# A change to a kernel

A Trainium2 kernel in Tile. Each change is traced through the code before it is run; then its result is given, and at the end why.

## The kernel

This version passes the check below. Parts that the changes do not touch are left out, as marked.

~~~python
from contextlib import ExitStack
import concourse.bass as bass
import concourse.tile as tile
from concourse import mybir
from concourse._compat import with_exitstack
# ... lines 6 to 11 stand in the diff
P = 128
HEADS = 16
HD = 64
EMB = 128
INNER = HEADS * HD
NC = INNER // P
DH = 341
FCH = [(0, 128), (128, 128), (256, 85)]
W = 32
NW = P // W
EPS = 1e-5
NEG = -1e30
LAG_PV = 2
LAG_T = 3
NVEC = 9
@with_exitstack
def body(ctx: ExitStack, tc: tile.TileContext, a, out: bass.AP):
    nc = tc.nc
    x = a["x"]
    B, S, _ = x.shape
    L = a["wqkv"].shape[0]
# ... lines 33 to 39 stand in the diff
    vp = stage1.enter_context(tc.tile_pool(name="vp", bufs=8))
    atp = stage1.enter_context(tc.tile_pool(name="atp", bufs=9))
    psum = stage1.enter_context(tc.tile_pool(name="psum", bufs=2, space=bass.MemoryType.PSUM))
    def pst(tag, bufs=2):
        return psum.tile([P, 512], F32, tag=tag, name=f"ps_{tag}", bufs=bufs)
    def tmpt(n=S):
        return tmp.tile([P, n], F32, tag="tmp", name="tmp_t")
    mm = nc.tensor.matmul
    ident = const.tile([P, P], F32, tag="ident", name="ident")
    make_identity(nc, ident)
    avg = const.tile([P, P], F32, tag="avg", name="avg")
    nc.vector.memset(avg, 1.0 / EMB)
    hsel = const.tile([P, 2], F32, tag="hsel", name="hsel")
    nc.vector.memset(hsel, 0.0)
    nc.vector.memset(hsel[0:HD, 0:1], 1.0)
    nc.vector.memset(hsel[HD:P, 1:2], 1.0)
    tabs = const.tile([P, NT, 4, HD], F32, tag="tabs", name="tabs")
    band = const.tile([P, 2, 2 * W], BF16, tag="band", name="band")
    ident16 = const.tile([P, P], BF16, tag="ident16", name="ident16")
# ... lines 59 to 73 stand in the diff
        xc = tmpt()
        nc.vector.tensor_tensor(xc, inT, mean[:, :S], ALU.subtract)
        sq = tmpt()
        nc.scalar.activation(sq, xc, AF.Square)
        var = pst("proj")
        for t in range(NT):
            mm(var[:, t : t + 1], lhsT=sq[:, t * P : (t + 1) * P], rhs=avg[:, 0:1], start=True, stop=True)
        rs = small.tile([P, NT], F32, tag="rs", name="rs")
        nc.vector.tensor_scalar(rs, var[:, 0:NT], EPS, None, ALU.add)
        nc.scalar.activation(rs, rs, AF.Sqrt)
        nc.vector.reciprocal(rs, rs)
        bc = pst("proj")
        for t in range(NT):
            nc.tensor.transpose(bc[:, t * P : (t + 1) * P], rs[:, t : t + 1].to_broadcast([P, P]), ident)
        nc.vector.tensor_tensor(outT, xc, bc[:, :S], ALU.mult)
        if g is not None:
            nc.vector.tensor_scalar(outT, outT, g, b, ALU.mult, ALU.add)
    def v_tile(xT_cols, wv, rows):
        vt = vp.tile([P, HEADS, HD + 1], F32, tag="v", name="v_t")
        nc.gpsimd.memset(vt[0:rows, :, HD : HD + 1], 1.0)
        for j in range(2):
            pv = pst("proj")
            mm(pv[0:rows, :], lhsT=xT_cols, rhs=wv[:, j * 512 : (j + 1) * 512], start=True, stop=True)
            dst = vt[0:rows, j * 8 : (j + 1) * 8, 0:HD]
            src = pv[0:rows, :].rearrange("p (h d) -> p h d", d=HD)
            if j == 0:
                nc.scalar.copy(dst, src)
            else:
                nc.vector.tensor_copy(dst, src)
        return vt
    def normalise(o):
        ov = o[:, 0 : 2 * (HD + 1)].rearrange("p (h d) -> p h d", d=HD + 1)
        rden = small.tile([P, 2, 1], F32, tag="rden", name="rden")
        nc.vector.reciprocal(rden, ov[:, :, HD : HD + 1])
        on = small.tile([P, 2, HD], F32, tag="on", name="on")
        nc.vector.tensor_tensor(on, ov[:, :, 0:HD], rden.to_broadcast([P, 2, HD]), ALU.mult)
        return on
    def attention(softmax, pv, side, first=()):
        items = [(c, t) for c in range(NC) for t in range(NT)]
        n = len(items)
        probs, ons, attnT = {}, {}, []
        at = None
        done = 0
        for k in range(n + LAG_T):
            if k < n:
                probs[k] = softmax(*items[k])
            if k < len(first):
                first[k]()
            while done < len(side) and done * n < (k + 1) * len(side):
                side[done]()
                done += 1
            if 0 <= k - LAG_PV < n:
                ons[k - LAG_PV] = normalise(pv(*items[k - LAG_PV], probs.pop(k - LAG_PV)))
            if k >= LAG_T:
                c, t = items[k - LAG_T]
                if t == 0:
                    at = pst("at", 1)
                nc.tensor.transpose(
                    at[:, t * P : (t + 1) * P], ons.pop(k - LAG_T).rearrange("p h d -> p (h d)"), ident
                )
                if t == NT - 1:
                    ac = atp.tile([P, S], F32, tag="attnT", name="attnT")
                    nc.vector.tensor_copy(ac, at[:, :S])
                    attnT.append(ac)
        return attnT
    def project_out(attnT, wo_):
        y = pst("proj")
        for c in range(NC):
            mm(y[:, :S], lhsT=wo_[:, c, :], rhs=attnT[c], start=(c == 0), stop=(c == NC - 1))
        return y
    with tc.tile_pool(name="s1", bufs=1) as s1, tc.tile_pool(name="s1r", bufs=3) as s1r:
        wq = s1.tile([P, INNER], F32, tag="wq", name="wq")
        wk = s1.tile([P, INNER], F32, tag="wk", name="wk")
        wv = s1.tile([P, INNER], F32, tag="wv", name="wv")
        wr = s1.tile([P, NC, EMB], F32, tag="wr", name="wr")
        emask = s1.tile([P, NT, S], F32, tag="emask", name="emask")
        xr = [s1.tile([P, NT, EMB], F32, tag=f"xr{b}", name=f"xr{b}") for b in range(B)]
        for b in range(B):
            nc.sync.dma_start(out=xr[b], in_=x[b].rearrange("(t p) e -> p t e", p=P))
        for t_, n_ in ((wv, "wv"), (wq, "wq"), (wk, "wk")):
            nc.scalar.dma_start(out=t_, in_=a[n_])
        nc.sync.dma_start(out=emask, in_=a["emask"])
        nc.sync.dma_start(out=wr, in_=a["wr"].rearrange("(c p) e -> p c e", p=P))
        nc.sync.dma_start(out=vecs, in_=a["vecs"])
        nc.sync.dma_start(out=band, in_=a["band"])
        nc.sync.dma_start(out=ident16, in_=a["ident16"])
        nc.sync.dma_start(out=tabs, in_=a["tabs"])
        x0T, xnT = [], []
        for b in range(B):
            xp = pst("pt")
            for t in range(NT):
                nc.tensor.transpose(xp[:, t * P : (t + 1) * P], xr[b][:, t, :], ident)
            xt = s1.tile([P, S], F32, tag=f"x0T{b}", name=f"x0T{b}")
            nc.scalar.copy(xt, xp[:, :S])
            x0T.append(xt)
        for b in range(B):
            xn = s1.tile([P, S], F32, tag=f"xnT{b}", name=f"xnT{b}")
            layernorm(x0T[b], xn)
            xnT.append(xn)
        def s1_v(b):
            return [v_tile(xnT[b][:, t * P : (t + 1) * P], wv, P) for t in range(NT)]
        def s1_qk(b, c):
            cols = slice(c * P, (c + 1) * P)
            qp = pst("proj")
            mm(qp[:, :S], lhsT=wq[:, cols], rhs=xnT[b], start=True, stop=True)
            qT = s1r.tile([P, S], F32, tag="qT", name="qT")
            nc.scalar.activation(qT, qp[:, :S], AF.Copy, scale=0.125)
            kp = pst("proj")
            mm(kp[:, :S], lhsT=wk[:, cols], rhs=xnT[b], start=True, stop=True)
            kT = s1r.tile([P, S], F32, tag="kT", name="kT")
            nc.scalar.copy(kT, kp[:, :S])
            return qT, kT
        ready = {0: (s1_v(0), {0: s1_qk(0, 0)})}
        for b in range(B):
            vts, qk = ready.pop(b)
            def softmax(c, t, qk=qk):
                qT, kT = qk[c]
                pr = s1r.tile([P, 2, S], F32, tag="pr", name="pr")
                nm = small.tile([P, 2], F32, tag="nm", name="nm")
                for h in range(2):
                    rows = slice(h * HD, (h + 1) * HD)
                    sc = pst("sc")
                    mm(sc[:, :S], lhsT=qT[rows, t * P : (t + 1) * P], rhs=kT[rows, :], start=True, stop=True)
                    nc.vector.tensor_reduce(nm[:, h : h + 1], sc[:, :S], AX.X, ALU.max, negate=True)
                    nc.scalar.activation(pr[:, h, :], sc[:, :S], AF.Exp, bias=nm[:, h : h + 1])
                return pr
            def pv(c, t, pr, vts=vts):
                o = pst("o", 1)
                pts = []
                for h in range(2):
                    pt = pst("pt")
                    for kt in range(NT):
                        nc.tensor.transpose(pt[:, kt * P : (kt + 1) * P], pr[:, h, kt * P : (kt + 1) * P], ident)
                    ptm = s1r.tile([P, S], F32, tag="ptm", name="ptm")
                    nc.vector.tensor_tensor(ptm, pt[:, :S], emask[:, t, :], ALU.mult)
                    pts.append(ptm)
                for h in range(2):
                    for kt in range(NT):
                        mm(
                            o[:, h * (HD + 1) : (h + 1) * (HD + 1)],
                            lhsT=pts[h][:, kt * P : (kt + 1) * P],
                            rhs=vts[kt][:, 2 * c + h, :],
                            start=(kt == 0),
                            stop=(kt == NT - 1),
                        )
                return o
            def step_qk(b_, c_, into):
                into[c_] = s1_qk(b_, c_)
            nothing = lambda: None
            side = []
            for c in range(1, NC):
                side += [lambda c=c, b=b, qk=qk: step_qk(b, c, qk)] + [nothing] * (NT - 1)
            if b + 1 < B:
                nxt = {}
                def step_next(b=b, nxt=nxt):
                    ready[b + 1] = (s1_v(b + 1), nxt)
                    step_qk(b + 1, 0, nxt)
                side += [step_next]
            side += [nothing] * (NC * NT - len(side))
            attnT = attention(softmax, pv, side)
# ... lines 234 to 287 stand in the diff
            scales.unsqueeze(1).to_broadcast([P, NT, 4 * HD]),
# ... lines 289 to 384 stand in the diff
                    )
# ... lines 386 to 461 stand in the diff
            g = tmpt()
            nc.scalar.activation(g[0:fn, :], gp[0:fn, 0, :], AF.Gelu, bias=vecs[0:fn, i, 6 + f : 7 + f])
            u = tmpt()
# ... lines 465 to 488 stand in the diff
        op = one_t()
        for t in range(NT):
            nc.tensor.transpose(op[:, t * P : (t + 1) * P], fin[:, t * P : (t + 1) * P], ident)
        ot = tmpt()
        nc.scalar.copy(ot, op[:, :S])
        nc.sync.dma_start(
            out=out[b].rearrange("(t p) e -> p t e", p=P),
            in_=ot.rearrange("p (t e) -> p t e", e=EMB),
        )
def _constants(n):
    import ml_dtypes
    import numpy as np
    f = np.float32
    half = np.arange(0, HD, 2, dtype=f)
    inv_freq = (f(1.0) / np.power(f(10000.0), half / f(HD))).astype(f)
    t = np.arange(n, dtype=f)
    freqs = (t[:, None] * inv_freq[None, :]).astype(f)
    base = ((half + f(0.4 * HD)) / f(1.4 * HD)).astype(f)
    power = (t - f(n // 2)) / f(W // 2)
    scale = np.power(base[None, :], power[:, None]).astype(f)
    cos, sin = np.cos(freqs), np.sin(freqs)
    inv = (f(1.0) / scale).astype(f)
    nt = n // P
    def by_token(lo, hi):
        return np.concatenate([lo, hi], 1).astype(f).reshape(nt, P, HD).transpose(1, 0, 2)
    tabs = np.stack(
        [
            by_token(cos * scale, cos * scale) * f(8.0),
            by_token(-sin * scale, sin * scale) * f(8.0),
            by_token(cos * inv, cos * inv),
            by_token(-sin * inv, sin * inv),
        ],
        axis=2,
    )
    q = np.arange(W)[:, None]
    k = np.arange(2 * W)[None, :] - W
    seen = (q >= k) & (q <= k + W)
    other = np.tile(np.where(seen, 0.0, NEG), (P // W, 1))
    first = other.copy()
    first[0:W] = np.where(seen & (k >= 0), 0.0, NEG)
    band = np.stack([first, other], 1).astype(ml_dtypes.bfloat16)
    key = np.arange(P)[:, None, None, None] + P * np.arange(nt)[None, None, :, None]
    qry = P * np.arange(nt)[None, :, None, None] + np.arange(P)[None, None, None, :]
    emask = np.where(key > qry, np.exp(-50.0), 1.0).astype(f).reshape(P, nt, n)
    ident16 = np.eye(P).astype(ml_dtypes.bfloat16)
    return {"tabs": tabs, "band": band, "emask": emask, "ident16": ident16}
def kernel(**inputs):
    import numpy as np
    import concourse.bacc as bacc
    from concourse.bass_utils import run_bass_kernel_spmd
    g = {k: np.asarray(v) for k, v in inputs.items()}
    x = g["L0_attn_x"]
    n_layers = g["L0_ffn_Wqkv"].shape[0]
    vecs = np.zeros((P, n_layers, NVEC), np.float32)
    for j, name in ((0, "L0_ffn_ln_g"), (1, "L0_ffn_ln_b"), (2, "L0_ffn_b2")):
        vecs[:, :, j] = g[name].T
    for half in range(2):
        for c, (f0, fn) in enumerate(FCH):
            vecs[:fn, :, 3 + 3 * half + c] = g["L0_ffn_b1"][:, half * DH + f0 : half * DH + f0 + fn].T
    qs, ks = g["L0_ffn_q_scale"], g["L0_ffn_k_scale"]
    swap = lambda s: np.roll(s, -(HD // 2), axis=1)
    scales = np.concatenate([qs, swap(qs), ks, swap(ks)], 1)
    arrays = {
        "x": x,
        "wq": g["L0_attn_Wq"],
        "wk": g["L0_attn_Wk"],
        "wv": g["L0_attn_Wv"],
        "wr": g["L0_attn_Wr"],
        "wqkv": g["L0_ffn_Wqkv"],
        "wo": g["L0_ffn_Wo"],
        "w1": g["L0_ffn_W1"],
        "w2": g["L0_ffn_W2"],
        "vecs": vecs,
        "scales": scales,
        **_constants(x.shape[1]),
    }
    arrays = {k: np.ascontiguousarray(v) for k, v in arrays.items()}
    nc = bacc.Bacc("TRN2", target_bir_lowering=False, num_devices=1)
    aps = {
        k: nc.dram_tensor(f"in_{k}_dram", v.shape, mybir.dt.from_np(v.dtype), kind="ExternalInput").ap()
# ... lines 569 to 575 left out
~~~

## The check

Each version is built for the chip and then run in the instruction-level simulator with its race detector on. The run must end, and the outputs must be finite and agree with the reference within bounds. A version can fail by a data race, a semaphore race, a deadlock, NaN or inf, wrong values, a read of memory that it has not written, or a refusal by the build. The simulator fills memory that was never written with NaN and refuses most reads of bytes that still belong to an earlier tile. Tile gives a tile its slot at its first write; tiles of one tag take their slots in the order in which the code first writes them, while other ready work may be reordered; a deadlock over slots is found when the kernel is built. The race detector takes semaphore waits and drains, with what follows from them, as order. Queue order serves between TensorE's matmuls and transposes, except in the row-tile case below; on another engine it does not order a compute instruction's write after an earlier compute instruction's read, whatever the distance. It also counts as data races, when nothing orders them, two engines on one PSUM bank and 32-partition quadrant, reads included; two matmuls from different row tiles of one tiling mode into one bank and quadrant; and two Pool instructions in which different Q7 cores both read or both write the same 16 partitions, the cores being counted from each operand's start partition. A wait on an engine's compute instruction covers its earlier compute instructions. Most reads of SBUF or PSUM bytes last written under another tensor's name are refused, padding included.

## Change 1, to the kernel above

~~~diff
--- before.py
+++ after.py
@@ -6,6 +6,7 @@
 from concourse.masks import make_identity
 F32 = mybir.dt.float32
 BF16 = mybir.dt.bfloat16
+I32 = mybir.dt.int32
 AF = mybir.ActivationFunctionType
 ALU = mybir.AluOpType
 AX = mybir.AxisListType
@@ -33,7 +34,7 @@
     NT = S // P
     const = ctx.enter_context(tc.tile_pool(name="const", bufs=1))
     res = ctx.enter_context(tc.tile_pool(name="res", bufs=1))
-    wts = ctx.enter_context(tc.tile_pool(name="wts", bufs=2))
+    wts = ctx.enter_context(tc.tile_pool(name="wts", bufs=1))
     tmp = ctx.enter_context(tc.tile_pool(name="tmp", bufs=7))
     small = ctx.enter_context(tc.tile_pool(name="small", bufs=4))
     stage1 = ExitStack()
@@ -59,15 +60,7 @@
     vecs = const.tile([P, L, NVEC], F32, tag="vecs", name="vecs")
     x1T = [res.tile([P, S], F32, tag=f"x1T{b}", name=f"x1T{b}") for b in range(B)]
     def new_xT():
-        return res.tile([P, S], F32, tag="xT", name="xT", bufs=B + 1)
-    def load_attn_weights(i):
-        w = wts.tile([P, 3 * INNER], F32, tag="wqkv", name=f"wqkv{i}")
-        for j in range(3):
-            nc.sync.dma_start(
-                out=w[:, j * INNER : (j + 1) * INNER],
-                in_=a["wqkv"][i, :, j * INNER : (j + 1) * INNER],
-            )
-        return w
+        return res.tile([P, S], F32, tag="xT", name="xT", bufs=B + 2)
     def layernorm(inT, outT, g=None, b=None):
         mean = pst("proj")
         mm(mean[:, :S], lhsT=avg, rhs=inT, start=True, stop=True)
@@ -234,54 +227,52 @@
             y = project_out(attnT, wr)
             nc.vector.tensor_tensor(x1T[b], y[:, :S], x0T[b], ALU.add)
     stage1.close()
-    s2 = ctx.enter_context(tc.tile_pool(name="s2", bufs=2))
-    wts2 = ctx.enter_context(tc.tile_pool(name="wts2", bufs=2))
+    s2 = ctx.enter_context(tc.tile_pool(name="s2", bufs=1))
     ps = ctx.enter_context(tc.tile_pool(name="ps2", bufs=1, space=bass.MemoryType.PSUM))
-    def load_other_weights(i):
-        o = wts2.tile([P, NC, EMB], F32, tag="wo", name=f"wo{i}")
+    def load_part(i, j):
+        w = wts.tile([P, INNER], F32, tag=f"w{j}", name=f"w{j}_{i}")
+        nc.sync.dma_start(out=w, in_=a["wqkv"][i, :, j * INNER : (j + 1) * INNER])
+        return w
+    def load_wo(i):
+        o = wts.tile([P, NC, EMB], F32, tag="wo", name=f"wo{i}")
         nc.sync.dma_start(out=o, in_=a["wo"][i].rearrange("(c p) e -> p c e", p=P))
-        w1 = wts2.tile([P, 2 * DH], F32, tag="w1", name=f"w1_{i}")
+        return o
+    def load_ffn(i):
+        w1 = wts.tile([P, 2 * DH], F32, tag="w1", name=f"w1_{i}")
         nc.sync.dma_start(out=w1, in_=a["w1"][i])
-        w2 = wts2.tile([P, len(FCH), EMB], F32, tag="w2", name=f"w2_{i}")
+        w2 = wts.tile([P, len(FCH), EMB], F32, tag="w2", name=f"w2_{i}")
         for f, (f0, fn) in enumerate(FCH):
             nc.sync.dma_start(out=w2[0:fn, f, :], in_=a["w2"][i, f0 : f0 + fn, :])
-        return o, w1, w2
-    def wide(tag, bufs):
-        return ps.tile([P, 2, 512], F32, tag=tag, name=f"ps_{tag}", bufs=bufs)
+        return w1, w2
     def proj_t():
-        return wide("proj", 2)
+        return ps.tile([P, 2, 512], F32, tag="proj", name="ps_proj", bufs=2)
     def att_t():
-        return wide("att", 1)
+        return ps.tile([P, 2, 512], F32, tag="att", name="ps_att", bufs=1)
     def one_t():
         return ps.tile([P, 512], F32, tag="one", name="ps_one", bufs=2)
-    def layernorm_2(inT, outT, g=None, b=None):
-        mean = one_t()
-        mm(mean[:, :S], lhsT=avg, rhs=inT, start=True, stop=True)
-        xc = tmpt()
-        nc.vector.tensor_tensor(xc, inT, mean[:, :S], ALU.subtract)
-        sq = tmpt()
-        nc.scalar.activation(sq, xc, AF.Square)
-        var = one_t()
-        for t in range(NT):
-            mm(var[:, t : t + 1], lhsT=sq[:, t * P : (t + 1) * P], rhs=avg[:, 0:1], start=True, stop=True)
-        rs = small.tile([P, NT], F32, tag="rs", name="rs")
-        nc.vector.tensor_scalar(rs, var[:, 0:NT], EPS, None, ALU.add)
-        nc.scalar.activation(rs, rs, AF.Sqrt)
-        nc.vector.reciprocal(rs, rs)
-        bc = one_t()
-        for t in range(NT):
-            nc.tensor.transpose(bc[:, t * P : (t + 1) * P], rs[:, t : t + 1].to_broadcast([P, P]), ident)
-        nc.vector.tensor_tensor(outT, xc, bc[:, :S], ALU.mult)
-        if g is not None:
-            nc.vector.tensor_scalar(outT, outT, g, b, ALU.mult, ALU.add)
+    def heads(ap):
+        return ap.rearrange("p (h d) -> p h d", d=HD)
+    def flat(pt):
+        return pt.rearrange("p a n -> p (a n)")
+    def rsqrt(v, n):
+        y = small.tile([P, n], F32, tag=f"y{n}", name="y")
+        t = small.tile([P, n], F32, tag=f"yt{n}", name="yt")
+        ti = t.bitcast(I32)
+        nc.vector.tensor_scalar(ti, v.bitcast(I32), 1, None, ALU.logical_shift_right)
+        nc.vector.tensor_scalar(y.bitcast(I32), ti, -1.0, 1597463007.0, ALU.mult, ALU.add)
+        for k in range(3):
+            nc.gpsimd.tensor_tensor(t, y, y, ALU.mult)
+            nc.gpsimd.tensor_tensor(t, t, v, ALU.mult)
+            nc.gpsimd.tensor_scalar(t, t, -0.5, 1.5, ALU.mult, ALU.add)
+            nc.gpsimd.tensor_tensor(y if k < 2 else v, y, t, ALU.mult)
     def shift_into(dst, src):
         nc.gpsimd.memset(dst[HD:P, 0:1], 0.0)
         nc.gpsimd.tensor_copy(dst[0:HD, :], src[0:HD, :])
         nc.gpsimd.tensor_copy(dst[HD:P, 1:S], src[HD:P, 0 : S - 1])
     def layer_tables(i):
-        scales = wts2.tile([P, 4 * HD], F32, tag="scales", name="scales")
+        scales = s2.tile([P, 4 * HD], F32, tag="scales", name="scales")
         nc.sync.dma_start(out=scales, in_=a["scales"][i : i + 1].to_broadcast([P, 4 * HD]))
-        lt = s2.tile([P, NT, 4, HD], F32, tag="lt", name="lt")
+        lt = s2.tile([P, NT, 4, HD], F32, tag="lt", name="lt", bufs=2)
         nc.gpsimd.tensor_tensor(
             lt.rearrange("p t f d -> p t (f d)"),
             tabs.rearrange("p t f d -> p t (f d)"),
@@ -289,96 +280,145 @@
             ALU.mult,
         )
         return lt
-    def heads(ap):
-        return ap.rearrange("p (h d) -> p h d", d=HD)
-    def flat(pt):
-        return pt.rearrange("p a n -> p (a n)")
-    def rotated(i, b, T, xs, w, lt, ss):
-        out = []
-        for j in range(2):
-            p = proj_t()
-            for a in range(2):
-                c0 = j * INNER + a * 512
-                mm(p[:, a, :], lhsT=xs[:, T * P : (T + 1) * P], rhs=w[:, c0 : c0 + 512], start=True, stop=True)
-            pf = flat(p)
-            sq = s2.tile([P, INNER], F32, tag="t1", name="sq", bufs=3)
-            nc.scalar.activation(sq, pf, AF.Square)
-            nc.vector.tensor_reduce(ss[:, j * HEADS : (j + 1) * HEADS], heads(sq), AX.X, ALU.add)
-            t0 = s2.tile([P, INNER], F32, tag="rot", name="rot", bufs=5)
-            nc.vector.tensor_tensor(
-                heads(t0), heads(pf), lt[:, T, 2 * j].unsqueeze(1).to_broadcast([P, HEADS, HD]), ALU.mult
+    class Unit:
+        def __init__(self, i, b, T):
+            self.i, self.b, self.T = i, b, T
+            self.r = [None, None]
+    def layernorm_steps(state, inT, g=None, b=None):
+        def mean():
+            m = one_t()
+            mm(m, lhsT=avg, rhs=inT(), start=True, stop=True)
+            xc = state["xc"] = tmpt()
+            nc.vector.tensor_tensor(xc, inT(), m, ALU.subtract)
+            sq = state["sq"] = tmpt()
+            nc.scalar.activation(sq, xc, AF.Square)
+        def var():
+            v = one_t()
+            for t in range(NT):
+                mm(v[:, t : t + 1], lhsT=state["sq"][:, t * P : (t + 1) * P], rhs=avg[:, 0:1], start=True, stop=True)
+            rs = state["rs"] = small.tile([P, NT], F32, tag="rs", name="rs")
+            nc.vector.tensor_scalar(rs, v[:, 0:NT], EPS, None, ALU.add)
+            rsqrt(rs, NT)
+        def scale():
+            bc = one_t()
+            for t in range(NT):
+                nc.tensor.transpose(
+                    bc[:, t * P : (t + 1) * P], state["rs"][:, t : t + 1].to_broadcast([P, P]), ident
+                )
+            h = state["h"] = s2.tile([P, S], F32, tag="hT", name="hT", bufs=2)
+            nc.vector.tensor_tensor(h, state["xc"], bc, ALU.mult)
+            if g is not None:
+                nc.vector.tensor_scalar(h, h, g, b, ALU.mult, ALU.add)
+        return mean, var, scale
+    def project(u, j):
+        p = proj_t()
+        for c in range(2):
+            mm(
+                p[:, c, :],
+                lhsT=u.xs[:, u.T * P : (u.T + 1) * P],
+                rhs=wpart[j][:, c * 512 : (c + 1) * 512],
+                start=True,
+                stop=True,
             )
-            t1 = s2.tile([P, INNER], F32, tag="t1", name="t1", bufs=3)
-            half = HD // 2
-            nc.vector.tensor_tensor(
-                t1.rearrange("p (h t d) -> p h t d", t=2, d=half),
-                pf.rearrange("p (h t d) -> p h t d", t=2, d=half)[:, :, ::-1, :],
-                lt[:, T, 2 * j + 1]
-                .rearrange("p (t d) -> p t d", t=2)
-                .unsqueeze(1)
-                .to_broadcast([P, HEADS, 2, half]),
-                ALU.mult,
-            )
-            nc.gpsimd.tensor_tensor(t0, t0, t1, ALU.add)
-            out.append(t0)
-        return out
-    def windows_of_v(T, xs, w, vw, vw_next):
-        p = proj_t()
-        for a in range(2):
-            c0 = 2 * INNER + a * 512
-            mm(p[:, a, :], lhsT=xs[:, T * P : (T + 1) * P], rhs=w[:, c0 : c0 + 512], start=True, stop=True)
-        vt = s2.tile([P, 2, NC, HD + 1], F32, tag="vt", name="vt")
+        return flat(p)
+    def square(u, j):
+        u.sq = s2.tile([P, INNER], F32, tag="t1", name="sq", bufs=3)
+        nc.scalar.activation(u.sq, u.p[j], AF.Square)
+    def sum_squares(u, j):
+        if j == 0:
+            u.ss = small.tile([P, 2 * HEADS], F32, tag="ss", name="ss")
+        nc.vector.tensor_reduce(u.ss[:, j * HEADS : (j + 1) * HEADS], heads(u.sq), AX.X, ALU.add)
+    def rotate(u, j):
+        t0 = u.r[j] = s2.tile([P, INNER], F32, tag="rot", name="rot", bufs=6)
+        lt, pf, half = u.lt, u.p[j], HD // 2
+        nc.vector.tensor_tensor(
+            heads(t0), heads(pf), lt[:, u.T, 2 * j].unsqueeze(1).to_broadcast([P, HEADS, HD]), ALU.mult
+        )
+        t1 = u.t1 = s2.tile([P, INNER], F32, tag="t1", name="t1", bufs=3)
+        nc.vector.tensor_tensor(
+            t1.rearrange("p (h t d) -> p h t d", t=2, d=half),
+            pf.rearrange("p (h t d) -> p h t d", t=2, d=half)[:, :, ::-1, :],
+            lt[:, u.T, 2 * j + 1]
+            .rearrange("p (t d) -> p t d", t=2)
+            .unsqueeze(1)
+            .to_broadcast([P, HEADS, 2, half]),
+            ALU.mult,
+        )
+    def add_rotated(u, j):
+        nc.gpsimd.tensor_tensor(u.r[j], u.r[j], u.t1, ALU.add)
+    def inverse_norms(u):
+        nc.vector.tensor_scalar(u.ss, u.ss, 1e-24, None, ALU.max)
+        rsqrt(u.ss, 2 * HEADS)
+    def over_norm(u, j):
+        nc.gpsimd.tensor_tensor(
+            heads(u.r[j]),
+            heads(u.r[j]),
+            u.ss[:, j * HEADS : (j + 1) * HEADS].unsqueeze(2).to_broadcast([P, HEADS, HD]),
+            ALU.mult,
+        )
+    def new_kT():
+        return s2.tile([P, NC, W + P], F32, tag="kT", name="kT", bufs=2)
+    def new_vw():
+        return s2.tile([P, NW, NC, HD + 1], F32, tag="vw", name="vw", bufs=4)
+    def v_windows(u, nxt):
+        vt = s2.tile([P, 2, NC, HD + 1], F32, tag="vt", name="vt", bufs=2)
         nc.gpsimd.memset(vt[:, :, :, HD : HD + 1], 1.0)
-        src = flat(p).rearrange("p (c a d) -> p a c d", a=2, d=HD)
-        for a in range(2):
-            nc.scalar.copy(vt[:, a, :, 0:HD], src[:, a])
+        src = u.p[2].rearrange("p (c a d) -> p a c d", a=2, d=HD)
+        for c in range(2):
+            nc.scalar.copy(vt[:, c, :, 0:HD], src[:, c])
+        if u.T == 0:
+            u.vw = new_vw()
+            for c in range(2):
+                nc.gpsimd.memset(u.vw[c * HD : c * HD + W, 0], 0.0)
+        if nxt is not None:
+            nxt.vw = new_vw()
         for j in range(NW):
             rows = slice(j * W, (j + 1) * W)
-            for a in range(2):
-                nc.sync.dma_start(out=vw[a * HD + W : (a + 1) * HD, j], in_=vt[rows, a])
-                to = vw[a * HD : a * HD + W, j + 1] if j + 1 < NW else None
-                if to is None and vw_next is not None:
-                    to = vw_next[a * HD : a * HD + W, 0]
-                if to is not None:
-                    nc.sync.dma_start(out=to, in_=vt[rows, a])
-    def transposed(r, dst, col0):
+            for c in range(2):
+                nc.sync.dma_start(out=u.vw[c * HD + W : (c + 1) * HD, j], in_=vt[rows, c])
+                if j + 1 < NW:
+                    nc.sync.dma_start(out=u.vw[c * HD : c * HD + W, j + 1], in_=vt[rows, c])
+                elif nxt is not None:
+                    nc.sync.dma_start(out=nxt.vw[c * HD : c * HD + W, 0], in_=vt[rows, c])
+    def transposed(src, g, dst, col0):
+        tp = one_t()
+        for c in range(4):
+            nc.tensor.transpose(
+                tp[:, c * P : (c + 1) * P], src[:, (4 * g + c) * P : (4 * g + c + 1) * P], ident
+            )
+        nc.scalar.copy(dst[:, 4 * g : 4 * g + 4, col0 : col0 + P], tp.rearrange("p (c t) -> p c t", c=4))
+    def transpose_q(u):
+        u.qT = s2.tile([P, NC, P], F32, tag="qT", name="qT", bufs=1)
         for g in range(2):
-            tp = one_t()
-            for c in range(4):
-                nc.tensor.transpose(
-                    tp[:, c * P : (c + 1) * P], r[:, (4 * g + c) * P : (4 * g + c + 1) * P], ident
-                )
-            nc.scalar.copy(dst[:, 4 * g : 4 * g + 4, col0 : col0 + P], tp.rearrange("p (c t) -> p c t", c=4))
-    def attend(T, qr, kr, rn, kT, kT_next, vw, wo_, xt, xn):
-        for j, r in ((0, qr), (1, kr)):
-            nc.gpsimd.tensor_tensor(
-                heads(r),
-                heads(r),
-                rn[:, j * HEADS : (j + 1) * HEADS].unsqueeze(2).to_broadcast([P, HEADS, HD]),
-                ALU.mult,
-            )
-        qT = s2.tile([P, NC, P], F32, tag="T", name="qT", bufs=5)
-        transposed(qr, qT, 0)
-        transposed(kr, kT, W)
-        if kT_next is not None:
-            nc.gpsimd.tensor_copy(kT_next[:, :, 0:W], kT[:, :, P : P + W])
+            transposed(u.r[0], g, u.qT, 0)
+    def transpose_k(u):
+        if u.T == 0:
+            u.kT = new_kT()
+            nc.gpsimd.memset(u.kT[:, :, 0:W], 0.0)
+        for g in range(2):
+            transposed(u.r[1], g, u.kT, W)
+    def carry_k(u, nxt):
+        if nxt is not None:
+            nxt.kT = new_kT()
+            nc.gpsimd.tensor_copy(nxt.kT[:, :, 0:W], u.kT[:, :, P : P + W])
+    def scores(u):
         sc = att_t()
-        for a in range(2):
+        for c in range(2):
             mm(
-                sc[:, a, :],
+                sc[:, c, :],
                 lhsT=ident16,
-                rhs=band[:, min(T, 1)].unsqueeze(1).to_broadcast([P, NC, 2 * W]),
+                rhs=band[:, min(u.T, 1)].unsqueeze(1).to_broadcast([P, NC, 2 * W]),
                 start=True,
                 stop=False,
                 skip_group_check=True,
             )
         for c in range(NC):
             for j in range(NW):
-                for a in range(2):
+                for h in range(2):
                     mm(
-                        sc[j * W : (j + 1) * W, a, c * 2 * W : (c + 1) * 2 * W],
-                        lhsT=qT[a * HD : (a + 1) * HD, c, j * W : (j + 1) * W],
-                        rhs=kT[a * HD : (a + 1) * HD, c, j * W : (j + 2) * W],
+                        sc[j * W : (j + 1) * W, h, c * 2 * W : (c + 1) * 2 * W],
+                        lhsT=u.qT[h * HD : (h + 1) * HD, c, j * W : (j + 1) * W],
+                        rhs=u.kT[h * HD : (h + 1) * HD, c, j * W : (j + 2) * W],
                         start=False,
                         stop=True,
                         skip_group_check=True,
@@ -386,76 +426,69 @@
         s3 = sc.rearrange("p a (c n) -> p a c n", n=2 * W)
         mx = small.tile([P, 2, NC], F32, tag="mx", name="mx")
         nc.vector.tensor_reduce(mx, s3, AX.X, ALU.max)
-        pr = s2.tile([P, NC, 2, 2 * W], F32, tag="pr", name="pr")
-        nc.vector.tensor_tensor(pr.rearrange("p c a n -> p a c n"), s3, mx.unsqueeze(3).to_broadcast([P, 2, NC, 2 * W]), ALU.subtract)
-        prf = pr.rearrange("p c a n -> p (c a n)")
-        nc.scalar.activation(prf, prf, AF.Exp)
-        pT = s2.tile([P, NC, P], F32, tag="T", name="pT", bufs=5)
-        on = s2.tile([P, NC, 2, HD], F32, tag="on", name="on", bufs=1)
+        u.pr = s2.tile([P, NC, 2, 2 * W], F32, tag="pr", name="pr", bufs=2)
+        nc.vector.tensor_tensor(
+            u.pr.rearrange("p c a n -> p a c n"), s3, mx.unsqueeze(3).to_broadcast([P, 2, NC, 2 * W]), ALU.subtract
+        )
+    def exponents(u):
+        u.prf = u.pr.rearrange("p c a n -> p (c a n)")
+        nc.scalar.activation(u.prf, u.prf, AF.Exp)
+    def transpose_p(u):
+        u.pT = s2.tile([P, NC, P], F32, tag="pT", name="pT", bufs=2)
         for g in range(2):
-            tp = one_t()
-            for c in range(4):
-                nc.tensor.transpose(tp[:, c * P : (c + 1) * P], prf[:, (4 * g + c) * P : (4 * g + c + 1) * P], ident)
-            nc.scalar.copy(pT[:, 4 * g : 4 * g + 4].rearrange("p c t -> p (c t)"), tp)
+            transposed(u.prf, g, u.pT, 0)
+    def times_v(u, g):
+        if g == 0:
+            u.on = s2.tile([P, NC, 2, HD], F32, tag="on", name="on", bufs=1)
+        o = att_t()
+        for c in range(4):
+            for j in range(NW):
+                for h in range(2):
+                    mm(
+                        o[j * W : (j + 1) * W, h, c * (HD + 1) : (c + 1) * (HD + 1)],
+                        lhsT=u.pT[h * HD : (h + 1) * HD, 4 * g + c, j * W : (j + 1) * W],
+                        rhs=u.vw[h * HD : (h + 1) * HD, j, 4 * g + c, :],
+                        start=True,
+                        stop=True,
+                    )
+        ov = o[:, :, 0 : 4 * (HD + 1)].rearrange("p a (c d) -> p a c d", d=HD + 1)
+        rden = small.tile([P, 2, 4, 1], F32, tag="rden", name="rden")
+        nc.vector.reciprocal(rden, ov[:, :, :, HD : HD + 1])
+        nc.vector.tensor_tensor(
+            u.on[:, 4 * g : 4 * g + 4].rearrange("p c a d -> p a c d"),
+            ov[:, :, :, 0:HD],
+            rden.to_broadcast([P, 2, 4, HD]),
+            ALU.mult,
+        )
+    def transpose_o(u):
+        u.aT = s2.tile([P, NC, P], F32, tag="aT", name="aT", bufs=2)
         for g in range(2):
-            o = att_t()
-            for c in range(4):
-                for j in range(NW):
-                    for a in range(2):
-                        mm(
-                            o[j * W : (j + 1) * W, a, c * (HD + 1) : (c + 1) * (HD + 1)],
-                            lhsT=pT[a * HD : (a + 1) * HD, 4 * g + c, j * W : (j + 1) * W],
-                            rhs=vw[a * HD : (a + 1) * HD, j, 4 * g + c, :],
-                            start=True,
-                            stop=True,
-                        )
-            ov = o[:, :, 0 : 4 * (HD + 1)].rearrange("p a (c d) -> p a c d", d=HD + 1)
-            rden = small.tile([P, 2, 4, 1], F32, tag="rden", name="rden")
-            nc.vector.reciprocal(rden, ov[:, :, :, HD : HD + 1])
-            nc.vector.tensor_tensor(
-                on[:, 4 * g : 4 * g + 4].rearrange("p c a d -> p a c d"),
-                ov[:, :, :, 0:HD],
-                rden.to_broadcast([P, 2, 4, HD]),
-                ALU.mult,
+            transposed(u.on.rearrange("p c a d -> p (c a d)"), g, u.aT, 0)
+    def project_out_2(u):
+        y = u.y = one_t()
+        for c in range(NC):
+            mm(y[:, 0:P], lhsT=wo_w[0][:, c, :], rhs=u.aT[:, c, :], start=(c == 0), stop=(c == NC - 1))
+    def residual(u):
+        if u.T == 0:
+            u.xn = new_xT()
+        else:
+            u.xn = units[u.n - 1].xn
+        cols = slice(u.T * P, (u.T + 1) * P)
+        nc.vector.tensor_tensor(u.xn[:, cols], u.y[:, 0:P], xT[u.b][:, cols], ALU.add)
+        if u.T + 1 == NT:
+            xT[u.b] = u.xn
+    class Ffn:
+        def __init__(self, i, b):
+            self.i, self.b, self.us, self.st = i, b, [], {}
+            self.mean, self.var, self.scale = layernorm_steps(
+                self.st, lambda: self.xs, vecs[:, i, 0:1], vecs[:, i, 1:2]
             )
-        aT = s2.tile([P, NC, P], F32, tag="T", name="aT", bufs=5)
-        transposed(on.rearrange("p c a d -> p (c a d)"), aT, 0)
-        y = one_t()
-        for c in range(NC):
-            mm(y[:, 0:P], lhsT=wo_[:, c, :], rhs=aT[:, c, :], start=(c == 0), stop=(c == NC - 1))
-        cols = slice(T * P, (T + 1) * P)
-        nc.vector.tensor_tensor(xn[:, cols], y[:, 0:P], xt[:, cols], ALU.add)
-    def new_kT():
-        return s2.tile([P, NC, W + P], F32, tag="kT", name="kT", bufs=2)
-    def new_vw():
-        return s2.tile([P, NW, NC, HD + 1], F32, tag="vw", name="vw", bufs=3)
-    def attention_layer(i, b, w, wo_, lt):
-        xs = s2.tile([P, S], F32, tag="xs", name="xs")
-        shift_into(xs, xT[b])
-        xn = new_xT()
-        kT, vw = new_kT(), new_vw()
-        nc.gpsimd.memset(kT[:, :, 0:W], 0.0)
-        for a in range(2):
-            nc.gpsimd.memset(vw[a * HD : a * HD + W, 0], 0.0)
-        for T in range(NT):
-            last = T + 1 == NT
-            kT_next, vw_next = (None, None) if last else (new_kT(), new_vw())
-            ss = small.tile([P, 2 * HEADS], F32, tag="ss", name="ss")
-            q, k = rotated(i, b, T, xs, w, lt, ss)
-            windows_of_v(T, xs, w, vw, vw_next)
-            nc.vector.tensor_scalar(ss, ss, 1e-24, None, ALU.max)
-            nc.scalar.activation(ss, ss, AF.Sqrt)
-            nc.vector.reciprocal(ss, ss)
-            attend(T, q, k, ss, kT, kT_next, vw, wo_, xT[b], xn)
-            kT, vw = kT_next, vw_next
-        xT[b] = xn
-    def ffn_layer(i, b, w1, w2):
-        xs = tmpt()
-        shift_into(xs, xT[b])
-        h = s2.tile([P, S], F32, tag="hT", name="hT")
-        layernorm_2(xs, h, vecs[:, i, 0:1], vecs[:, i, 1:2])
-        us = []
-        for f, (f0, fn) in enumerate(FCH):
+        def shift(self):
+            self.xs = tmpt()
+            shift_into(self.xs, xT[self.b])
+        def chunk(self, f):
+            i, (f0, fn), h = self.i, FCH[f], self.st["h"]
+            w1 = ffn_w[0][0]
             gp = proj_t()
             mm(gp[0:fn, 0, :], lhsT=w1[:, DH + f0 : DH + f0 + fn], rhs=h, start=True, stop=True)
             mm(gp[0:fn, 1, :], lhsT=w1[:, f0 : f0 + fn], rhs=h, start=True, stop=True)
@@ -465,24 +498,126 @@
             nc.vector.scalar_tensor_tensor(
                 u[0:fn, :], gp[0:fn, 1, :], vecs[0:fn, i, 3 + f : 4 + f], g[0:fn, :], ALU.add, ALU.mult
             )
-            us.append(u)
-        y = one_t()
-        for f, (f0, fn) in enumerate(FCH):
-            mm(y, lhsT=w2[0:fn, f, :], rhs=us[f][0:fn, :], start=(f == 0), stop=(f == len(FCH) - 1))
-        xn = new_xT()
-        nc.vector.scalar_tensor_tensor(xn, y, vecs[:, i, 2:3], xT[b], ALU.add, ALU.add)
-        xT[b] = xn
-    xT = []
+            self.us.append(u)
+        def out(self):
+            w2 = ffn_w[0][1]
+            y = one_t()
+            for f, (f0, fn) in enumerate(FCH):
+                mm(y, lhsT=w2[0:fn, f, :], rhs=self.us[f][0:fn, :], start=(f == 0), stop=(f == len(FCH) - 1))
+            xn = new_xT()
+            nc.vector.scalar_tensor_tensor(xn, y, vecs[:, self.i, 2:3], xT[self.b], ALU.add, ALU.add)
+            xT[self.b] = xn
+            if self.b + 1 == B and self.i + 1 < L:
+                ffn_w[0] = load_ffn(self.i + 1)
+    units = [Unit(i, b, T) for i in range(L) for b in range(B) for T in range(NT)]
+    for n, u in enumerate(units):
+        u.n = n
+    wpart = [load_part(0, j) for j in range(3)]
+    wo_w = [load_wo(0)]
+    ffn_w = [load_ffn(0)]
+    xT = [None] * B
+    def unit(n):
+        return units[n] if 0 <= n < len(units) else None
+    def follower(u):
+        return units[u.n + 1] if u.T + 1 < NT else None
+    def begin(u):
+        if u is None:
+            return
+        if u.T == 0:
+            u.xs = s2.tile([P, S], F32, tag="xs", name="xs", bufs=2)
+            shift_into(u.xs, xT[u.b])
+            if u.b == 0:
+                u.lt = layer_tables(u.i)
+            else:
+                u.lt = units[u.n - 1].lt
+        else:
+            u.xs, u.lt = units[u.n - 1].xs, units[u.n - 1].lt
+        u.p = [None] * 3
+    def do_project(u, j):
+        u.p[j] = project(u, j)
+        if u.b + 1 == B and u.T + 1 == NT and u.i + 1 < L:
+            wpart[j] = load_part(u.i + 1, j)
+    def slot(n, ffn):
+        u, prev, nxt, new = unit(n), unit(n - 1), unit(n + 1), unit(n + 2)
+        if u:
+            scores(u)
+        if new:
+            do_project(new, 0)
+            square(new, 0)
+        if u:
+            exponents(u)
+        if prev:
+            project_out_2(prev)
+            if prev.b + 1 == B and prev.T + 1 == NT and prev.i + 1 < L:
+                wo_w[0] = load_wo(prev.i + 1)
+        if new:
+            sum_squares(new, 0)
+        if prev:
+            residual(prev)
+        if ffn and n % NT == 0:
+            ffn.shift()
+        if new:
+            rotate(new, 0)
+            do_project(new, 2)
+            v_windows(new, follower(new))
+        if u:
+            transpose_p(u)
+        if new:
+            add_rotated(new, 0)
+            do_project(new, 1)
+            square(new, 1)
+        if u:
+            times_v(u, 0)
+        if new:
+            sum_squares(new, 1)
+        if nxt:
+            transpose_q(nxt)
+        if u:
+            times_v(u, 1)
+        if ffn and n % NT == 1:
+            ffn.var()
+        if ffn and n % NT == 2:
+            ffn.chunk(0)
+        if new:
+            inverse_norms(new)
+            over_norm(new, 0)
+        if nxt:
+            transpose_k(nxt)
+        if new:
+            rotate(new, 1)
+            add_rotated(new, 1)
+            over_norm(new, 1)
+        if nxt:
+            carry_k(nxt, follower(nxt))
+        if ffn:
+            if n % NT == 0:
+                ffn.mean()
+            if n % NT == 1:
+                ffn.scale()
+            if n % NT == 2:
+                ffn.chunk(1)
+                ffn.chunk(2)
+            if n % NT == 3:
+                ffn.out()
+        begin(unit(n + 3))
+        if u:
+            transpose_o(u)
     for b in range(B):
+        st = {}
+        steps = layernorm_steps(st, lambda b=b: x1T[b])
+        for s_ in steps:
+            s_()
         t_ = new_xT()
-        layernorm_2(x1T[b], t_)
-        xT.append(t_)
-    for i in range(L):
-        w, (wo_, w1, w2) = load_attn_weights(i), load_other_weights(i)
-        lt = layer_tables(i)
-        for b in range(B):
-            attention_layer(i, b, w, wo_, lt)
-            ffn_layer(i, b, w1, w2)
+        nc.vector.tensor_copy(t_, st["h"])
+        xT[b] = t_
+    with tc.manual_schedule():
+        begin(units[0])
+        ffn = None
+        for n in range(-2, len(units) + NT):
+            if n >= NT and n % NT == 0:
+                prev = units[n - 1]
+                ffn = Ffn(prev.i, prev.b)
+            slot(n, ffn)
     for b in range(B):
         fin = tmpt()
         nc.vector.tensor_tensor(fin, x1T[b], xT[b], ALU.add)
~~~

### Trace

1. Hunks in order.
 - Adds the name `I32`.
 - Pool `wts` goes from `bufs=2` to `bufs=1`.
 - `xT` goes from B+1 to B+2 slots; `load_attn_weights` is removed.
 - `s2` becomes `bufs=1` with per-tag counts, and `wts2` is gone. `load_part` uses tags `w{j}`, `load_wo` uses `wo`, `load_ffn` uses `w1` and `w2`, all in `wts`. `rsqrt` (integer view plus Newton steps on Pool) replaces Sqrt and reciprocal. `scales` moves to `s2`.
 - Attention is split into unit functions with tags `t1` 3, `rot` 6, `kT` 2, `vw` 4, `vt` 2, `qT` 1, `pr` 2, `pT` 2, `on` 1, `aT` 2, `xs` 2.
 - The FFN is split into steps; `hT` has 2 slots.
 - A driver runs `slot(n, ffn)` from n = -2 under `tc.manual_schedule()`, with weight reloads after last uses.

2. Shapes. `mm(m, lhsT=avg, rhs=inT())` fills a [P, 512] PSUM tile, so S = 512 and NT = 4. B and L are input dimensions whose values are not printed.

3. PSUM. `proj` is 2 tiles of two banks, `att` one of two banks, `one` two of one bank: 4 + 2 + 2 = 8 banks, all of them. In a slot, `scores` takes `att` and frees it after `u.pr`; `times_v(u,0)` and `times_v(u,1)` follow in turn. `u.y = one_t()` is read by `residual(prev)` in the same slot, with no other `one_t` written between. `p[0]`, `p[2]` and `p[1]` share two `proj` slots: `p[1]` needs `p[0]` or `p[2]` released, and `p[0]` is released after `rotate(new, 0)`, which is written earlier. `chunk(0)` comes after `times_v(u,1)`, while `p[1]` is held until `rotate(new, 1)`; `p[2]` was released by `v_windows`, so one slot is free. This closes.

4. `rot` with 6 slots: units n+1 and n+2 each hold two, and unit n's are dead after `transpose_q` and `transpose_k` in slot n-1. At most four are live. `t1` with 3: `sq` then `t1`, each consumed within the slot. `kT` with 2: in slot n, `carry_k(nxt, ...)` writes the kT of n+2, needing the slot of unit n, whose last reader `scores(u)` stands at the head of slot n. This closes.

5. `vw` with 4: `v_windows(new)` in slot n touches the vw of n+2 and n+3, while n and n+1 are live: four, with n-1's last read in slot n-1. For a new batch at T = 0, its own vw is written then, and the `nxt` one is the next. Zeroed rows at `c*HD : c*HD+W` in window 0 are separate from the DMA rows. This closes.

6. `rsqrt`. The `t` and `y` tiles are written through `ti` and `y.bitcast(I32)`, views of the same tiles. `ALU.logical_shift_right` by 1 goes through int32. The second instruction computes 1597463007 - ti in fp32, rounding low bits of a seed only; three Newton steps remove that. Pool operands are all in SBUF: `v` is `rs` or `u.ss`. The result lands in `v` at k = 2. This closes.

7. Lookahead. `begin(unit(n + 3))` with T = 0 reads `xT[u.b]`. Within a layer, unit 4B (next layer, b = 0) begins in slot 4B-3, while `ffn.out` for b = 0 runs in slot 7. For B of 3 or more, 4B-3 is at least 9, past 7. For B = 2 it would be slot 5, too early. B is not printed, so nothing is claimed from this.

8. Space, roughly: `s2` about 136 KiB, `tmp` 14, `wts` about 16, `const` and `small` about 11, and `res` 20 at B = 4, together near 197 KiB against about 208 usable. No finding at such a B.

9. Weight tags. What names does `wts` hold? `load_part` has `wts.tile([P, INNER], F32, tag=f"w{j}", ...)` and is called by `wpart = [load_part(0, j) for j in range(3)]`, giving tags `w0`, `w1`, `w2`. `load_ffn` has `wts.tile([P, 2 * DH], F32, tag="w1", ...)` and `wts.tile([P, len(FCH), EMB], F32, tag="w2", ...)`. Same pool, same tags, and the pool has `bufs=1`. Formerly the FFN tiles lived in `wts2` and the attention weights had the tag `wqkv`, so nothing met. Different shapes under one tag share slots of the largest size, so this is a sharing and not a refusal.

10. Order of first writes for tag `w1`: `w1_0` from `load_part(0, 1)`, then the FFN tile from `load_ffn(0)`. The second must take the single slot when the first is released, which is after the last reader of `wpart[1]` in layer 0: `project(u, 1)` of unit 4B-1, in slot n = 4B-3. Tag `w2` behaves the same through `wpart[2]` and `project(u, 2)`.

11. Can the FFN load simply wait? It is `nc.sync.dma_start(out=w1, in_=a["w1"][i])`, written before the manual block, on the queue that also carries the window copies `nc.sync.dma_start(out=u.vw[...], in_=vt[rows, c])` of slot -2. If the load sits at its written place, those copies stand behind it. `times_v(u, 0)` in slot 0 reads `u.vw`, and TensorE runs its matmuls in order, so the projections of later slots never run and `wpart[1]` is never released: a cycle.

12. Could a reordering of the load save it? Slot 6 runs `ffn.chunk(0)` for b = 0, which reads `ffn_w[0][0]`. With B of 3 or more the last `project(u, 1)` is in slot 9 or later, behind that matmul, while the matmul needs the load that needs that projection. A cycle remains whatever the place of the DMA. With B = 2 the release is in slot 5, but with a second layer `load_part(1, 1)` is next under tag `w1` and needs the FFN tile released; that tile's last reader for b = 1 is in slot 10, while `project` of unit 8 needs the new part in slot 6. Again a cycle.

13. The reloads in `do_project`, `slot` and `Ffn.out` are placed after last uses of their own tiles and would close if the tags were distinct; `w0` and `wo` do close.

14. Weighing. The shared `w1` and `w2` tags with one slot are met first, when slots are assigned at build, and for B of 3 or more hold on any placement of the load. The B = 2 staleness of step 7 is conditional and would show only in a run. The forecast is a slot deadlock found by the build.

Verdict before the run: it deadlocks (chance of passing: 3 in 100).

### Result

The version deadlocked.

~~~text
DeadlockException: Deadlock detected!
Tile w1_0_5645 (needed by I-5646, InstDMACopy from kernel.py::242) is waiting for a slot of tag 'w1' of pool 'wts' (bufs=1); all of that tag's slots are held by w1_0_5639.
Tile w2_0_5647 (needed by I-5648, InstDMACopy from kernel.py::245) is waiting for a slot of tag 'w2' of pool 'wts' (bufs=1); all of that tag's slots are held by w2_0_5641.
If the tiles on a line above must be live at the same time, raise bufs= for their tag or give some of them another tag.
  line 707, in kernel: with tile.TileContext(nc) as tc:
~~~

## Trying a fix

Step 9 found this fault: in pool `wts` with bufs=1, `w1_0_5645` and `w2_0_5647` from `load_ffn` wait on slots held by `w1_0_5639` and `w2_0_5641` from `load_part`. Distinct FFN tags supply separate slots without adding copies of the attention weights.

~~~diff
--- before.py
+++ after.py
@@ -239,7 +239,7 @@
         return o
     def load_ffn(i):
-        w1 = wts.tile([P, 2 * DH], F32, tag="w1", name=f"w1_{i}")
+        w1 = wts.tile([P, 2 * DH], F32, tag="ffn1", name=f"ffn1_{i}")
         nc.sync.dma_start(out=w1, in_=a["w1"][i])
-        w2 = wts.tile([P, len(FCH), EMB], F32, tag="w2", name=f"w2_{i}")
+        w2 = wts.tile([P, len(FCH), EMB], F32, tag="ffn2", name=f"ffn2_{i}")
         for f, (f0, fn) in enumerate(FCH):
             nc.sync.dma_start(out=w2[0:fn, f, :], in_=a["w2"][i, f0 : f0 + fn, :])
~~~

Each weight tag then has one live tile, and every reload is written after the last use of its predecessor. The two new tags add 2,728 and 1,536 bytes per partition, bringing `wts` to about 20.2 KiB; the total stays near 201 KiB at B = 4. The first deadlock may still hide another fault: a stale `xT` read at B = 2, or trouble with the integer views in `rsqrt`. A pass is more likely than not. Chance of passing: 68 in 100.

The patched version passed the check.

The pass confirms that the shared tags were the fault and that no second fault showed at the checked sizes; the patched version was not run on a chip. The patch cures the fault for the check and gives up only 4,264 bytes per partition before padding, keeping one slot per weight tag and the reloads. Renaming the tags in `load_part` instead would separate the same tiles.

## Why change 1 failed

The language's rule is that tiles of one tag in one pool share that tag's `bufs` slots, whatever their shapes. Before the change, the attention weights had the tag `wqkv` in `wts`, and the FFN weights had `w1` and `w2` in the separate pool `wts2`. The two kinds of tile could not meet, and each pool had two slots per tag.

On a chip. The build stops while the instructions are being ordered, so no program exists and nothing reaches a chip.

The trace in hindsight. The forecast was right. Steps 9 and 10 decided it, and both hold.

Step 11 rests on an assumption, "If the load sits at its written place"; step 12 covers other placements for B of 3 or more, and for B = 2 with a second layer. B and L are not printed.

Step 7's doubt about B = 2 is in lines that the patched version keeps. Since that version passed, the case of B = 2 with a second layer likely does not arise here. The patched version also fits in SBUF with its two extra tags, which settles the space question of step 8 at the checked sizes.

To carry over. When a change merges tile pools or builds tags with an f-string, expand every tag in the pool and look for two kinds of tile under one name; then check whether the `bufs` slots can hold all of those that are live together.
